# A change to a kernel

A Trainium2 kernel in raw Bass. Each change is traced through the code before it is run; then its result is given, and at the end why.

## The inputs

From the reference program:

~~~python
kernel_name = 'mk_vit_tower_d1_tok_img1024_r4_e381e9'
~~~

The reference program's inputs, by name, type and shape:

~~~text
x: float32 [64, 3, 96, 96]
L0_tok_W: float32 [256, 768]
L0_tok_b: float32 [256]
L0_tok_cls_token: float32 [1, 1, 256]
L0_tok_pos_embedding: float32 [1, 37, 256]
L0_attn_Wq: float32 [256, 1024]
L0_attn_bq: float32 [1024]
L0_attn_Wk: float32 [256, 1024]
L0_attn_bk: float32 [1024]
L0_attn_Wv: float32 [256, 1024]
L0_attn_bv: float32 [1024]
L0_attn_Wo: float32 [1024, 256]
L0_attn_bo: float32 [256]
L0_ffn_q_node_w: float32 [15, 256]
L0_ffn_q_node_b: float32 [15]
L0_ffn_q_w1: float32 [16, 256, 64]
L0_ffn_q_b1: float32 [16, 64]
L0_ffn_q_w2: float32 [16, 64, 256]
L0_ffn_q_b2: float32 [16, 256]
L0_ffn_k_node_w: float32 [15, 256]
L0_ffn_k_node_b: float32 [15]
L0_ffn_k_w1: float32 [16, 256, 64]
L0_ffn_k_b1: float32 [16, 64]
L0_ffn_k_w2: float32 [16, 64, 256]
L0_ffn_k_b2: float32 [16, 256]
L0_ffn_v_node_w: float32 [15, 256]
L0_ffn_v_node_b: float32 [15]
L0_ffn_v_w1: float32 [16, 256, 64]
L0_ffn_v_b1: float32 [16, 64]
L0_ffn_v_w2: float32 [16, 64, 256]
L0_ffn_v_b2: float32 [16, 256]
~~~

## The kernel

This version passes the check below. Parts that the changes do not touch are left out, as marked.

~~~python
import concourse.bass as bass
from concourse import mybir
from contextlib import ExitStack
import numpy as np
IMAGES, CHANNELS, SIDE, PATCH, D = 64, 3, 96, 16, 256
PATCHES = (SIDE // PATCH) ** 2
PER_TILE = 3
ROWS = PER_TILE * (PATCHES + 1) + 1
TILES = -(-IMAGES // PER_TILE)
GT = 4
GROUPS = -(-TILES // GT)
TAIL = TILES - GT * (GROUPS - 1)
W = GT * ROWS
KX = CHANNELS * PATCH * PATCH // 128
KD = D // 128
HEADS, HD = 16, 64
PAIRS = HEADS // 2
INNER = HEADS * HD
# ... lines 19 to 27 left out
WT = 2 * GT * KX * ROWS
WQ = WT + 2 * KX * D
WSIZE = 2 * KD * INNER
WK, WV, WO = WQ + WSIZE, WQ + 2 * WSIZE, WQ + 3 * WSIZE
ARENA = WO + WSIZE
W1 = [0, WQ, WV]
W2 = [WSIZE, WK, WO]
STAGE = 1024
NODE_W = -1
PIECES, _at = [], 0
# ... lines 38 to 43 left out
WT_PIECES = 2
HALF_PIECES = 4
P1_PIECES = WT_PIECES + 2 * HALF_PIECES + 1
SLOTS = 4
EARLY = P1_PIECES + 4
CONSTS = 4
CONSTS2 = 5
def first_group(g):
    return isinstance(g, int) and g == 0
def build_program(nc, x, weights, pos, tok, ident, mask, mask_bias, bv, bo, cols, e_mask, b1, b2, steer, out):
    f32, f32r, bf16 = mybir.dt.float32, mybir.dt.float32r, mybir.dt.bfloat16
    ALU, ACT, AX = mybir.AluOpType, mybir.ActivationFunctionType, mybir.AxisListType
    R = ROWS
    HW = GT * R // 2
    with ExitStack() as ctx:
        def sb(name, shape, dt=f32):
            return ctx.enter_context(nc.sbuf_tensor("sb_" + name, shape, dt))
        def sem(name):
            return ctx.enter_context(nc.semaphore(name))
        arena = sb("arena", [128, ARENA], f32r)
# ... lines 64 to 68 left out
        routeT = sb("routeT", [128, W], bf16)
        selT = sb("selT", [128, W], f32r)
        bitsT = sb("bitsT", [128, W], bf16)
# ... lines 72 to 74 left out
        h_all = sb("h_all", [128, TILES, D])
        xn = sb("xn", [R, GT, D])
        q_pad = sb("q_pad", [128, 2, 2, GT, 2, R], f32r)
        k_high = sb("k_high", [128, 2, W], f32r)
        v_sb = sb("v_sb", [128, 2, GT, D])
        s_sb = sb("s_sb", [128, 2, GT, 2 * R])
        bv_sb = sb("bv_sb", [R, INNER])
# ... lines 82 to 86 left out
        cols_sb = sb("cols_sb", [128, 2 * PAIRS + 3])
# ... lines 88 to 95 left out
        rstd2 = sb("rstd2", [R, TILES])
        neg_max = sb("neg_max", [R, GT])
        row_sum = sb("row_sum", [R, GT])
# ... lines 99 to 104 stand in the diff
        soft_in = s_sb[0:R, 0, 0:2, :].rearrange("p a b -> p (a b)")
        probs = s_sb[0:R, 0, 2:4, :].rearrange("p a b -> p (a b)")
        probsT = s_sb[0:R, 1, 0:2, :].rearrange("p a b -> p (a b)")
        v2 = v_sb[0:R, 0, :, :]
        out_sb = v_sb[0:R, 1, :, :]
        banks = [ctx.enter_context(nc.psum_tensor(f"bank{i}", [128, 512], f32)) for i in range(8)]
        ring = banks[0:2]
# ... lines 112 to 118 stand in the diff
        consts2 = sem("consts2")
        pos_ready = sem("pos_ready")
        bias_in = sem("bias_in")
# ... lines 122 to 128 left out
        piece_hi = sem("piece_hi")
        piece_lo = sem("piece_lo")
# ... lines 131 to 143 left out
        v_done = sem("v_done")
        v_ready = sem("v_ready")
        q_done = sem("q_done")
        q_hi = sem("q_hi")
        k_hi = sem("k_hi")
        q_ready = sem("q_ready")
        k_done = sem("k_done")
        k_ready = sem("k_ready")
# ... lines 152 to 156 left out
        wo_done = sem("wo_done")
        h2_ready = sem("h2_ready")
# ... lines 159 to 161 left out
        score_done = sem("score_done")
        bits_ready = sem("bits_ready")
        count_done = sem("count_done")
        route_ready = sem("route_ready")
# ... lines 166 to 184 left out
        def in_w(base, k, c, n, low):
            at = c // 512 * STAGE + k * 512 + c % 512
            return part(base, KD * INNER, low)[:, at:at + n]
        def out_w(base, c, m, n, low):
            return part(base, CH * D, low)[:, c * D + m:c * D + m + n]
        def piece_dst(i, low):
            _, n, dst, size, off = PIECES[i]
            if dst == NODE_W:
                return node_w[:, low, :, :].rearrange("p k n -> p (k n)")
            return part(dst, size, low)[:, off:off + n]
        def slot(i):
# ... lines 196 to 202 stand in the diff
            else:
                at, arrived, turn = (i - EARLY) % 2, staged3, (i - EARLY) // 2 + 1
                dst = (v_stage[:, 1, 0:n], s_stage[:, 0:n])[at]
            return dst, arrived[at], 16 * turn
# ... lines 207 to 214 stand in the diff
                body(g, GT, GT)
            body(GROUPS - 2, GT, TAIL)
            body(GROUPS - 1, TAIL, 0)
        block = ctx.enter_context(nc.Block())
        @block.sync
        def _(sp):
# ... lines 221 to 223 left out
            def load_piece(i):
                at, n, _, _, _ = PIECES[i]
                dst, arrived, _ = slot(i)
                if SLOTS <= i < P1_PIECES:
                    sp.wait_ge(piece_lo, i + 1 - SLOTS)
                if P1_PIECES + 2 <= i < EARLY or i >= EARLY + 2:
                    sp.wait_ge(piece_lo, i - 1)
                sp.dma_start(dst, weights[:, at:at + n]).then_inc(arrived, 16)
# ... lines 232 to 237 left out
            for dst, src in ((pos_sb, pos), (xn[:, 0, :], tok), (id_sb, ident), (cols_sb, cols)):
                sp.dma_start(dst[:, :], src[:, :]).then_inc(consts, 16)
            for i in range(SLOTS, P1_PIECES):
                load_piece(i)
                if i == SLOTS:
                    for dst, src in ((bo_sb, bo), (bv_sb, bv), (mask_sb, mask), (maskb_sb, mask_bias), (steer_sb, steer)):
                        sp.dma_start(dst[:, :], src[:, :]).then_inc(consts2, 16)
# ... lines 245 to 253 left out
            sp.wait_ge(o_done, PAIRS * (2 * (GROUPS - 1) + TAIL // 2))
# ... lines 255 to 265 left out
        def _(pool):
            nc.gpsimd.memset(q_pad[:, :, :, :, :, :].bitcast(f32), 0.0).then_inc(prelude, 1)
            def split_biases():
# ... lines 269 to 271 left out
                pool.wait_ge(piece_lo, P1_PIECES)
# ... lines 273 to 280 left out
                nc.gpsimd.tensor_tensor(b2_all[low, :], b2_raw[low, :], b2_all[low, :].bitcast(f32),
                                        ALU.subtract).then_inc(bias_step, 1)
                pool.wait_ge(bias_step, 2)
                for i in range(3):
# ... lines 285 to 291 left out
                    if i < 2:
                        nc.gpsimd.tensor_tensor(b1_raw, b1_raw, piece, ALU.subtract).then_inc(bias_step, 1)
                        pool.wait_ge(bias_step, 2 * i + 4)
            pool.wait_ge(consts2, 16 * CONSTS2)
            def add_bo(g, nt):
                pool.wait_ge(xn_ready, g + 1)
                h = h_all[0:R, tiles_of(g, 0, nt), :]
                nc.gpsimd.tensor_tensor(h, h, bo_sb[:, :].unsqueeze(1).to_broadcast([R, nt, D]), ALU.add).then_inc(bo_added, 1)
            def x_split_lo(g, half):
                pool.wait_ge(x_hi, 2 * g + half + 1)
                n = 2 * KX * R
                nc.gpsimd.tensor_tensor(arena[:, XLO + half * n:XLO + (half + 1) * n],
                                        x_raw[:, 2 * half:2 * half + 2, :].rearrange("p t n -> p (t n)"),
                                        arena[:, XHI + half * n:XHI + (half + 1) * n].bitcast(f32),
                                        ALU.subtract).then_inc(x_lo, 1)
# ... lines 307 to 316 left out
            add_bo(GROUPS - 1, TAIL)
            def split_piece(i):
                src, arrived, value = slot(i)
                pool.wait_ge(arrived, value)
# ... lines 321 to 326 stand in the diff
                cut = tiles_of(g, 0, nt)
                nc.gpsimd.tensor_tensor(xn[:, 0:nt, :], h_all[0:R, cut, :], mean2[:, cut].unsqueeze(2).to_broadcast([R, nt, D]),
                                        ALU.subtract).then_inc(centred, 1)
                pool.wait_ge(centred, g + 1)
                nc.gpsimd.tensor_tensor(xn[:, 0:nt, :], xn[:, 0:nt, :], rstd2[:, cut].unsqueeze(2).to_broadcast([R, nt, D]),
                                        ALU.mult).then_inc(xn_ready, 1)
            normalise(0, GT)
            per = 2
            at = P1_PIECES
# ... lines 336 to 348 stand in the diff
        @block.scalar
        def _(act):
            def split_hi(i):
                src, arrived, value = slot(i)
                act.wait_ge(arrived, value)
                nc.scalar.activation(piece_dst(i, 0), src, ACT.Copy).then_inc(piece_hi, 1)
            def x_split_hi(g, half):
# ... lines 356 to 359 left out
                nc.scalar.activation(arena[:, XHI + half * n:XHI + (half + 1) * n],
# ... lines 361 to 363 left out
                act.wait_ge(var_ready, g + 1)
                nc.scalar.activation(std[:, 0:nt], mv[:, 0:nt, 1], ACT.Sqrt).then_inc(std_ready, 1)
            def transposed_hi(n, nt):
# ... lines 367 to 384 stand in the diff
                    act.wait_ge(wo_done, PAIRS * g + j - 1)
                for tp in range(nt // 2):
                    act.wait_ge(o_done, 2 * PAIRS * g + nt // 2 * j + tp + 1)
                    for half in range(2):
                        rows = slice(HD * half, HD * (half + 1))
                        src = o_ps[tp][rows, 0:2 * HW].rearrange("p (t h r) -> p t h r", t=2, h=2)
                        last = nc.scalar.activation(
                            pairT[rows, j % 2, 0, tp * HW:(tp + 1) * HW].rearrange("p (t r) -> p t r", r=R),
                            src[:, :, half, :], ACT.Copy)
                    last.then_inc(o_hi, 1)
            for i in (0, 1):
                split_hi(i)
                x_split_hi(0, i)
            for i in range(2, 6):
# ... lines 399 to 420 stand in the diff
            for_groups(act, attention)
            root2(GROUPS - 1, TAIL)
            def hidden_hi(g, nt, s):
# ... lines 424 to 426 left out
                nc.scalar.activation(pairT[:, s % 3, 0, 0:nt * R], hid_ps[s % 3][:, 0:nt * R], ACT.Relu).then_inc(hid_hi, 1)
            def probs_out(g, nt):
                act.wait_ge(pt_done, g + 1)
                nc.scalar.activation(probsT[:, 0:nt * R], ring[1][0:R, 0:nt * R], ACT.Copy).then_inc(pt_ready, 1)
            def ffn(g, nt, nxt, first=False):
# ... lines 432 to 437 stand in the diff
                            for m in range(KD):
                                last = nc.scalar.activation(qT[:, tree, m, 0:nt * R], down[m][:, 0:nt * R], ACT.Copy)
                            last.then_inc(down_q, 1)
                    if s == 2 and not first:
                        exps(g - 1, GT)
                    if s == 5 and not first:
                        probs_out(g - 1, GT)
                    if s == TREES * CH and nxt:
# ... lines 446 to 460 left out
        def _(dve):
            def split_lo(i):
                src, _, _ = slot(i)
                dve.wait_ge(piece_hi, i + 1)
                nc.vector.tensor_tensor(piece_dst(i, 1), src, piece_dst(i, 0).bitcast(f32),
                                        ALU.subtract).then_inc(piece_lo, 1)
            def x_split_lo(g, half):
                dve.wait_ge(x_hi, 2 * g + half + 1)
                n = 2 * KX * R
                nc.vector.tensor_tensor(arena[:, XLO + half * n:XLO + (half + 1) * n],
                                        x_raw[:, 2 * half:2 * half + 2, :].rearrange("p t n -> p (t n)"),
                                        arena[:, XHI + half * n:XHI + (half + 1) * n].bitcast(f32),
                                        ALU.subtract).then_inc(x_lo, 1)
            def embed(g, nt):
# ... lines 475 to 481 stand in the diff
                dve.wait_ge(h_ready, 2 * g + nt // 2)
                nc.vector.memset(bearer[:, 0:1], 0.0)
                for t in range(nt):
                    last = nc.vector.bn_stats(stats[:, t, :], h_all[0:R, tiles_of(g, t, 1), :].rearrange("p t n -> p (t n)"))
                last.then_inc(stat_step, 1)
                dve.wait_ge(stat_step, base + 1)
# ... lines 488 to 491 left out
                dve.wait_ge(stat_step, base + 2)
                nc.vector.tensor_scalar(mv[:, 0:nt, 1], mv[:, 0:nt, 1], EPS, None, ALU.add).then_inc(var_ready, 1)
            def normalise(g, nt):
                dve.wait_ge(std_ready, g + 1)
                nc.vector.reciprocal(rstd[:, 0:nt], std[:, 0:nt]).then_inc(stat_step, 1)
                dve.wait_ge(stat_step, 3 if first_group(g) else 5 * g + 1)
                if not first_group(g):
                    dve.wait_ge(t_done, KD * g)
                for t in range(nt):
                    last = nc.vector.tensor_scalar(xn[:, t, :], h_all[0:R, tiles_of(g, t, 1), :].rearrange("p t n -> p (t n)"),
                                                   mv[:, t, 0:1], rstd[:, t:t + 1], ALU.subtract, ALU.mult)
                last.then_inc(xn_ready, 1)
            def transposed_lo(n, nt):
                for k in range(KD):
# ... lines 506 to 532 stand in the diff
                if j >= 2:
                    dve.wait_ge(o_done, 2 * PAIRS * g + nt // 2 * (j - 1))
                for tp in range(nt // 2):
                    dve.wait_ge(s_done, 2 * PAIRS * g + nt // 2 * j + tp + 1)
                    nc.vector.tensor_tensor(s_sb[0:R, j % 2, 2 * tp:2 * tp + 2, :].rearrange("p t (h r) -> p (t h) r", h=2),
                                            s_ps[tp][0:R, 0:2 * HW].rearrange("p (b r) -> p b r", r=R),
                                            mask_sb[:, :].unsqueeze(1).to_broadcast([R, 4, R]), ALU.mult).then_inc(s_ready, 1)
            def o_evac_lo(g, nt, j):
                for tp in range(nt // 2):
                    dve.wait_ge(o_hi, 2 * PAIRS * g + nt // 2 * j + tp + 1)
                    for half in range(2):
                        rows = slice(HD * half, HD * (half + 1))
                        src = o_ps[tp][rows, 0:2 * HW].rearrange("p (t h r) -> p t h r", t=2, h=2)
                        cut = slice(tp * HW, (tp + 1) * HW)
                        last = nc.vector.tensor_tensor(
                            pairT[rows, j % 2, 1, cut].rearrange("p (t r) -> p t r", r=R), src[:, :, half, :],
                            pairT[rows, j % 2, 0, cut].bitcast(f32).rearrange("p (t r) -> p t r", r=R), ALU.subtract)
                    last.then_inc(o_lo, 1)
            def residual(g, nt):
                dve.wait_ge(wo_done, PAIRS * (g + 1))
                dve.wait_ge(bo_added, g + 1)
                for tp in range(nt // 2):
                    h = h_all[0:R, tiles_of(g, 2 * tp, 2), :]
                    nc.vector.tensor_tensor(h, wo_acc[tp][0:R, :].rearrange("p (t n) -> p t n", t=2), h, ALU.add).then_inc(h2_ready, 1)
            def moments2(g, nt):
                dve.wait_ge(h2_ready, 2 * g + nt // 2)
# ... lines 559 to 562 left out
                base = 5 * g + (6 if nt == GT else 3)
                dve.wait_ge(stat_step, base + 1)
# ... lines 565 to 568 left out
                dve.wait_ge(stat_step, base + 2)
                nc.vector.tensor_copy(mean2[:, tiles_of(g, 0, nt)], mv[:, 0:nt, 0])
                nc.vector.tensor_scalar(var2[:, tiles_of(g, 0, nt)], mv[:, 0:nt, 1], EPS, None, ALU.add).then_inc(var2_ready, 1)
# ... lines 572 to 577 stand in the diff
            for i in (2, 3):
                split_lo(i)
            dve.wait_ge(consts, 16 * CONSTS)
            nc.vector.tensor_tensor(pos_sb[:, :], pos_sb[:, :], xn[:, 0, :], ALU.add).then_inc(pos_ready, 1)
# ... lines 582 to 634 stand in the diff
                                               pairT[:, s % 3, 0, 0:nt * R].bitcast(f32), ALU.max, ALU.subtract).then_inc(hid_lo, 1)
            def softmax_in(g, nt):
                dve.wait_ge(att_done, g + 1)
                nc.vector.scalar_tensor_tensor(soft_in[:, 0:nt * R].rearrange("p (t r) -> p t r", r=R),
                                               ring[0][0:R, 0:nt * R].rearrange("p (t r) -> p t r", r=R), float(D) ** -0.5,
                                               maskb_sb[:, :].unsqueeze(1).to_broadcast([R, nt, R]),
                                               ALU.mult, ALU.add).then_inc(soft_step, 1)
# ... lines 642 to 646 left out
            def finish(g, nt):
# ... lines 648 to 650 left out
                if not first_group(g):
                    dve.wait_ge(stored, 16 * g)
                for tp in range(nt // 2):
                    dve.wait_ge(av_done, 2 * g + tp + 1)
                    for t in (2 * tp, 2 * tp + 1):
                        last = nc.vector.scalar_tensor_tensor(out_sb[:, t, :], ring[tp][0:R, t % 2 * D:(t % 2 + 1) * D],
                                                              row_inv[:, t:t + 1],
# ... lines 658 to 665 stand in the diff
                        hidden_lo(g, nt, s)
                    if s == 1 and not first:
                        softmax_in(g - 1, GT)
                    if s == 7 and not first:
                        finish(g - 1, GT)
                    if s == TREES * CH and nxt:
                        transposed_lo(GROUPS + g + 1, nxt)
# ... lines 673 to 682 left out
            ffn(GROUPS - 2, GT, TAIL)
            ffn(GROUPS - 1, TAIL, 0)
            softmax_in(GROUPS - 1, TAIL)
            finish(GROUPS - 1, TAIL)
        @block.tensor
        def _(pe):
            def embed(g, nt):
                for t in range(nt):
# ... lines 691 to 699 stand in the diff
                        last.then_inc(tok_done, 1)
            def turn(n, nt):
                pe.wait_ge(xn_ready, n + 1)
                for k in range(KD):
                    for t in range(nt):
# ... lines 705 to 734 stand in the diff
                for t in range(nt):
                    if t % 2 == 0:
                        if j:
                            pe.wait_ge(s_ready, 2 * PAIRS * g + nt // 2 * (j - 1) + t // 2 + 1)
                    for n, (a, b) in enumerate(PRODUCTS):
                        last = nc.tensor.matmul(s_ps[t // 2][0:R, t % 2 * 2 * R:(t % 2 + 1) * 2 * R],
                                                (k_low if a else k_high)[:, j % 2, t * R:(t + 1) * R],
# ... lines 742 to 745 left out
            def mix(g, nt, j):
                pe.wait_ge(v_ready, PAIRS * g + nt // 2 * (j // 2 + 1))
# ... lines 748 to 757 left out
            def project_out(g, nt, j):
                pe.wait_ge(o_lo, 2 * PAIRS * g + nt // 2 * (j + 1))
                if j == 0 and not first_group(g):
                    pe.wait_ge(h2_ready, 2 * g)
                for t in range(nt):
                    for n, (a, b) in enumerate(PRODUCTS):
                        last = nc.tensor.matmul(wo_acc[t // 2][0:R, t % 2 * D:(t % 2 + 1) * D],
                                                pairT[:, j % 2, a, t * R:(t + 1) * R], out_w(WO, j, 0, D, b),
                                                start=(j == 0 and n == 0 and t % 2 == 0),
# ... lines 767 to 772 stand in the diff
                    for a, b in PRODUCTS:
                        last = nc.tensor.matmul(side[:, 0:nt * R], node_w[:, a, k, :], xT[:, b, k, 0:nt * R],
                                                start=(n == 0), stop=(n == 5))
                        n += 1
                last.then_inc(score_done, 1)
            def path_counts(g, nt):
                pe.wait_ge(bits_ready, g + 1)
                nc.tensor.matmul(ring[1][:, 0:nt * R], steer_sb[:, 0:128], bitsT[:, 0:nt * R],
# ... lines 781 to 830 stand in the diff
                    pe.wait_ge(hid_lo, 3 * CH * g + s - 2)
                elif not first_group(g):
                    pe.wait_ge(hid_lo, 3 * CH * g)
                n = 0
                for k in range(KD):
                    for a, b in PRODUCTS:
                        nc.tensor.matmul(hid_ps[s % 3][:, 0:nt * R], in_w(W1[tree], k, 128 * c, 128, a),
                                         xT[:, b, k, 0:nt * R], start=(n == 0), stop=False)
                        n += 1
                if s == 0:
                    pe.wait_ge(route_ready, 2 * g + 2)
# ... lines 842 to 877 left out
            def turn_probs(g, nt):
                pe.wait_ge(exp_ready, g + 1)
                for t in range(nt):
                    last = nc.tensor.transpose(ring[1][0:R, t * R:(t + 1) * R], probs[:, t * R:(t + 1) * R], id_sb[0:R, 0:R])
                last.then_inc(pt_done, 1)
            def weigh(g, nt):
                pe.wait_ge(pt_ready, g + 1)
                pe.wait_ge(down_v, g + 1)
                for t in range(nt):
                    last = nc.tensor.matmul(ring[t // 2][0:R, t % 2 * D:(t % 2 + 1) * D], probsT[:, t * R:(t + 1) * R],
# ... lines 888 to 896 stand in the diff
                    if first and s % CH == 0 and s < TREES * CH:
# ... lines 898 to 903 stand in the diff
                        pe.wait_ge(route_ready, 2 * g + 2)
                        turn_probs(g - 1, GT)
                    if s == 7 and not first:
                        weigh(g - 1, GT)
                    if s == TREES * CH and nxt:
                        if not first:
                            pe.wait_ge(out_ready, 2 * g)
                        turn(GROUPS + g + 1, nxt)
# ... lines 912 to 1006 left out
~~~

## The check

Each version is built for the chip and then run in the instruction-level simulator with its race detector on. The run must end, and the outputs must be finite and agree with the reference within bounds. A version can fail by a data race, a semaphore race, a deadlock, NaN or inf, wrong values, a read of memory that it has not written, or a refusal by the build. The simulator fills memory that was never written with NaN and refuses most reads of bytes that still belong to an earlier tile.

## Change 1, to the kernel above

~~~diff
--- before.py
+++ after.py
@@ -99,6 +99,7 @@
         row_inv = sb("row_inv", [R, GT])
         h_stage = h_all[:, 3 * GT:5 * GT, :].rearrange("p t n -> p (t n)")
         k_low = pairT[:, 2, :, :]
+        first_stage = h_all[:, GT:5 * GT, :].rearrange("p t n -> p (t n)")
         v_stage = v_sb[:, :, :, :].rearrange("p a t n -> p a (t n)")
         s_stage = s_sb[:, :, :, :].rearrange("p a t n -> p (a t n)")
         qT = x_flat[:, 0:2 * KD * W].rearrange("p (z k w) -> p z k w", z=2, k=KD)
@@ -112,7 +113,7 @@
         wo_acc = banks[2:4]
         s_ps = banks[4:6]
         o_ps = banks[6:8]
-        hid_ps = banks[2:5]
+        hid_ps = [banks[4], banks[3], banks[2]]
         down = banks[5:7]
         side = banks[7]
         consts = sem("consts")
@@ -196,7 +197,7 @@
             n = PIECES[i][1]
             if i < P1_PIECES:
                 at, arrived, turn = i % SLOTS, staged, i // SLOTS + 1
-                dst = v_stage[:, at, 0:n] if at < 2 else h_stage[:, (at - 2) * STAGE:(at - 2) * STAGE + n]
+                dst = first_stage[:, at * STAGE:at * STAGE + n]
             elif i < EARLY:
                 at, arrived, turn = (i - P1_PIECES) % 2, staged2, (i - P1_PIECES) // 2 + 1
                 dst = x_flat[:, at * STAGE:at * STAGE + n]
@@ -207,8 +208,17 @@
         PRODUCTS = [(0, 0), (0, 1), (1, 0)]
         def tiles_of(g, lo, n):
             return bass.ds(g * GT + lo, n)
-        def bank_of(nt, pair):
-            return pair if nt == GT else 1
+        def embed_bank(nt, tp):
+            return ring[tp if nt == GT else 1]
+        def v_bank(nt, quarter, tp):
+            if nt == GT:
+                return ring[tp]
+            return wo_acc[1] if quarter else ring[1]
+        def qk_banks(nt, j):
+            return (s_ps[1], o_ps[1]) if nt < GT and j % 2 else (ring[0], ring[1])
+        def late_pieces(g, j):
+            i = P1_PIECES - 5 + j - 1
+            return (i,) if first_group(g) and j <= 5 else ()
         def for_groups(eng, body):
             body(0, GT, GT)
             with eng.Fori(1, GROUPS - 2) as g:
@@ -321,6 +331,10 @@
                 nc.gpsimd.tensor_copy(piece_dst(i, 0), src).then_inc(piece_hi, 1)
                 pool.wait_ge(piece_hi, i + 1)
                 nc.gpsimd.tensor_tensor(piece_dst(i, 1), src, piece_dst(i, 0).bitcast(f32), ALU.subtract).then_inc(piece_lo, 1)
+            def split_piece_lo(i):
+                src, _, _ = slot(i)
+                pool.wait_ge(piece_hi, i + 1)
+                nc.gpsimd.tensor_tensor(piece_dst(i, 1), src, piece_dst(i, 0).bitcast(f32), ALU.subtract).then_inc(piece_lo, 1)
             def normalise(g, nt):
                 pool.wait_ge(rstd2_ready, g + 1)
                 pool.wait_ge(t_done, KD * (GROUPS + g))
@@ -336,13 +350,8 @@
             pool.wait_ge(tok_done, 2 * (GROUPS - 1) + TAIL // 2)
             for i in range(at, at + 2 * per):
                 split_piece(i)
-            pool.wait_ge(q_done, PAIRS * GROUPS)
-            pool.wait_ge(k_done, PAIRS * GROUPS)
-            for i in range(at + 2 * per, at + 5 * per):
-                split_piece(i)
-            pool.wait_ge(wo_done, PAIRS * GROUPS)
-            for i in range(at + 5 * per, at + 6 * per):
-                split_piece(i)
+            for i in range(at + 2 * per, at + 6 * per):
+                split_piece_lo(i)
             with pool.Fori(1, GROUPS - 1) as g:
                 normalise(g, GT)
             normalise(GROUPS - 1, TAIL)
@@ -367,18 +376,19 @@
                 for k in range(KD):
                     act.wait_ge(t_done, KD * n + k + 1)
                     nc.scalar.activation(xT[:, 0, k, 0:nt * R], ring[k][:, 0:nt * R], ACT.Copy).then_inc(xT_hi, 1)
-            def qk_evac_hi(g, nt, j):
+            def q_evac_hi(g, nt, j):
                 act.wait_ge(q_done, PAIRS * g + j + 1)
                 if j >= 2:
                     act.wait_ge(s_done, 2 * PAIRS * g + nt // 2 * (j - 1))
                 for half in range(2):
                     rows = slice(HD * half, HD * (half + 1))
                     last = nc.scalar.activation(q_pad[rows, 0, j % 2, 0:nt, half, :],
-                                                ring[0][rows, 0:nt * R].rearrange("p (t r) -> p t r", r=R),
+                                                qk_banks(nt, j)[0][rows, 0:nt * R].rearrange("p (t r) -> p t r", r=R),
                                                 ACT.Identity, bias=cols_sb[rows, j:j + 1])
                 last.then_inc(q_hi, 1)
+            def k_evac_hi(g, nt, j):
                 act.wait_ge(k_done, PAIRS * g + j + 1)
-                nc.scalar.activation(k_high[:, j % 2, 0:nt * R], ring[1][:, 0:nt * R], ACT.Identity,
+                nc.scalar.activation(k_high[:, j % 2, 0:nt * R], qk_banks(nt, j)[1][:, 0:nt * R], ACT.Identity,
                                      bias=cols_sb[:, PAIRS + j:PAIRS + j + 1]).then_inc(k_hi, 1)
             def o_evac_hi(g, nt, j):
                 if j >= 2:
@@ -399,22 +409,29 @@
                 split_hi(i)
             root(0, GT)
             transposed_hi(0, GT)
-            for i in range(6, P1_PIECES):
-                split_hi(i)
+            q_evac_hi(0, GT, 0)
+            k_evac_hi(0, GT, 0)
             def attention(g, nt, nxt):
-                for j in range(PAIRS + 3):
+                for j in range(1, PAIRS + 3):
                     if j < PAIRS:
-                        qk_evac_hi(g, nt, j)
+                        q_evac_hi(g, nt, j)
+                        k_evac_hi(g, nt, j)
+                    for i in late_pieces(g, j):
+                        split_hi(i)
                     if j in (1, 2) and 2 * (j - 1) < nxt:
                         x_split_hi(g + 1, j - 1)
-                    if j == 3 and not first_group(g):
-                        root2(g - 1, GT)
-                    if j == 6 and nxt:
+                    if j == 7 and nxt:
                         root(g + 1, nxt)
                     if j == 8:
                         transposed_hi(g + 1, nxt or GT)
                     if 2 <= j < PAIRS + 2:
                         o_evac_hi(g, nt, j - 2)
+                    if j == 3 and not first_group(g):
+                        root2(g - 1, GT)
+                    if j == PAIRS + 1 and nxt:
+                        q_evac_hi(g + 1, nxt, 0)
+                    if j == PAIRS + 2 and nxt:
+                        k_evac_hi(g + 1, nxt, 0)
             def root2(g, nt):
                 act.wait_ge(var2_ready, g + 1)
                 nc.scalar.activation(std2[:, tiles_of(g, 0, nt)], var2[:, tiles_of(g, 0, nt)], ACT.Sqrt).then_inc(std2_ready, 1)
@@ -432,6 +449,12 @@
                 for s in range(TREES * CH + 2):
                     if s < TREES * CH:
                         hidden_hi(g, nt, s)
+                    if first and s % 2 == 0 and EARLY + s // 2 < len(PIECES):
+                        if s == 0:
+                            act.wait_ge(q_done, PAIRS * GROUPS)
+                            act.wait_ge(k_done, PAIRS * GROUPS)
+                            act.wait_ge(wo_done, PAIRS * GROUPS)
+                        split_hi(EARLY + s // 2)
                     for tree in range(2):
                         if s == CH * (tree + 1) + 1:
                             act.wait_ge(down_done, 3 * CH * g + CH * (tree + 1))
@@ -475,7 +498,7 @@
                 for tp in range(nt // 2):
                     dve.wait_ge(tok_done, 2 * g + tp + 1)
                     nc.vector.tensor_tensor(h_all[0:R, tiles_of(g, 2 * tp, 2), :],
-                                            ring[bank_of(nt, tp)][0:R, :].rearrange("p (t n) -> p t n", t=2),
+                                            embed_bank(nt, tp)[0:R, :].rearrange("p (t n) -> p t n", t=2),
                                             pos_sb[:, :].unsqueeze(1).to_broadcast([R, 2, D]), ALU.add).then_inc(h_ready, 1)
             def moments(g, nt):
                 base = 0 if first_group(g) else 5 * g - 2
@@ -506,27 +529,27 @@
                     dve.wait_ge(xT_hi, KD * n + k + 1)
                     nc.vector.tensor_tensor(xT[:, 1, k, 0:nt * R], ring[k][:, 0:nt * R],
                                             xT[:, 0, k, 0:nt * R].bitcast(f32), ALU.subtract).then_inc(xT_lo, 1)
-            def v_evac(g, nt, quarter):
+            def v_evac(g, nt, quarter, tp):
                 if quarter >= 2:
                     dve.wait_ge(o_done, 2 * PAIRS * g + nt // 2 * (2 * quarter - 2))
-                for tp in range(nt // 2):
-                    dve.wait_ge(v_done, PAIRS * g + nt // 2 * quarter + tp + 1)
-                    nc.vector.tensor_tensor(v_sb[0:R, quarter % 2, 2 * tp:2 * tp + 2, :],
-                                            ring[bank_of(nt, tp)][0:R, :].rearrange("p (t n) -> p t n", t=2),
-                                            bv_sb[:, quarter * D:(quarter + 1) * D].unsqueeze(1).to_broadcast([R, 2, D]),
-                                            ALU.add).then_inc(v_ready, 1)
-            def qk_evac_lo(g, nt, j):
+                dve.wait_ge(v_done, PAIRS * g + nt // 2 * quarter + tp + 1)
+                nc.vector.tensor_tensor(v_sb[0:R, quarter % 2, 2 * tp:2 * tp + 2, :],
+                                        v_bank(nt, quarter, tp)[0:R, :].rearrange("p (t n) -> p t n", t=2),
+                                        bv_sb[:, quarter * D:(quarter + 1) * D].unsqueeze(1).to_broadcast([R, 2, D]),
+                                        ALU.add).then_inc(v_ready, 1)
+            def q_evac_lo(g, nt, j):
                 dve.wait_ge(q_hi, PAIRS * g + j + 1)
                 for half in range(2):
                     rows = slice(HD * half, HD * (half + 1))
                     last = nc.vector.scalar_tensor_tensor(q_pad[rows, 1, j % 2, 0:nt, half, :],
-                                                          ring[0][rows, 0:nt * R].rearrange("p (t r) -> p t r", r=R),
+                                                          qk_banks(nt, j)[0][rows, 0:nt * R].rearrange("p (t r) -> p t r", r=R),
                                                           cols_sb[rows, j:j + 1],
                                                           q_pad[rows, 0, j % 2, 0:nt, half, :].bitcast(f32),
                                                           ALU.add, ALU.subtract)
                 last.then_inc(q_ready, 1)
+            def k_evac_lo(g, nt, j):
                 dve.wait_ge(k_hi, PAIRS * g + j + 1)
-                nc.vector.scalar_tensor_tensor(k_low[:, j % 2, 0:nt * R], ring[1][:, 0:nt * R],
+                nc.vector.scalar_tensor_tensor(k_low[:, j % 2, 0:nt * R], qk_banks(nt, j)[1][:, 0:nt * R],
                                                cols_sb[:, PAIRS + j:PAIRS + j + 1], k_high[:, j % 2, 0:nt * R].bitcast(f32),
                                                ALU.add, ALU.subtract).then_inc(k_ready, 1)
             def s_evac(g, nt, j):
@@ -572,6 +595,15 @@
             def invert2(g, nt):
                 dve.wait_ge(std2_ready, g + 1)
                 nc.vector.reciprocal(rstd2[:, tiles_of(g, 0, nt)], std2[:, tiles_of(g, 0, nt)]).then_inc(rstd2_ready, 1)
+            def route_bits(g, nt):
+                dve.wait_ge(score_done, g + 1)
+                nc.vector.tensor_scalar(bitsT[:, 0:nt * R], side[:, 0:nt * R], cols_sb[:, 2 * PAIRS:2 * PAIRS + 1], 0.0,
+                                        ALU.add, ALU.is_ge).then_inc(bits_ready, 1)
+            def route(g, nt):
+                for n, (dst, src) in enumerate(((routeT, ring[1]), (selT, side))):
+                    dve.wait_ge(count_done, 2 * g + n + 1)
+                    nc.vector.tensor_scalar(dst[:, 0:nt * R], src[:, 0:nt * R], cols_sb[:, 2 * PAIRS + 1 + n:2 * PAIRS + 2 + n],
+                                            None, ALU.is_ge).then_inc(route_ready, 1)
             for i in (0, 1):
                 split_lo(i)
                 x_split_lo(0, i)
@@ -582,53 +614,62 @@
             dve.wait_ge(pos_ready, 1)
             embed(0, GT)
             moments(0, GT)
-            for i in (4, 5):
-                split_lo(i)
             normalise(0, GT)
+            split_lo(4)
             transposed_lo(0, GT)
-            for i in range(6, P1_PIECES):
-                split_lo(i)
+            split_lo(5)
             dve.wait_ge(consts2, 16 * CONSTS2)
-            dve.wait_ge(piece_lo, P1_PIECES)
+            for tp in range(2):
+                v_evac(0, GT, 0, tp)
+            q_evac_lo(0, GT, 0)
+            k_evac_lo(0, GT, 0)
             def attention(g, nt, nxt):
-                for j in range(PAIRS + 3):
+                for j in range(1, PAIRS + 3):
                     if j < PAIRS:
                         if j % 2 == 0:
-                            v_evac(g, nt, j // 2)
+                            for tp in range(nt // 2):
+                                v_evac(g, nt, j // 2, tp)
                         if j == 5 and nxt:
-                            if not first_group(g):
+                            if first_group(g):
+                                dve.wait_ge(piece_lo, P1_PIECES - 2)
+                            else:
                                 dve.wait_ge(bias_rows, 16 * 3 * TREES)
                             embed(g + 1, nxt)
-                        qk_evac_lo(g, nt, j)
-                    if j == 0 and not first_group(g):
+                        q_evac_lo(g, nt, j)
+                        k_evac_lo(g, nt, j)
+                    if j == 8:
+                        transposed_lo(g + 1, nxt or GT)
+                    if j < PAIRS + 1:
+                        s_evac(g, nt, j - 1)
+                    for i in late_pieces(g, j):
+                        split_lo(i)
+                    if j == 1 and not first_group(g):
                         residual(g - 1, GT)
+                    if j == 7 and nxt:
+                        normalise(g + 1, nxt)
+                    if j == PAIRS + 1 and nxt:
+                        v_evac(g + 1, nxt, 0, 0)
+                    elif j == PAIRS + 1:
+                        route_bits(0, GT)
+                    if 2 <= j < PAIRS + 2:
+                        o_evac_lo(g, nt, j - 2)
+                    if j == PAIRS + 1 and nxt:
+                        q_evac_lo(g + 1, nxt, 0)
+                    if j == PAIRS + 2 and nxt:
+                        if nxt == GT:
+                            v_evac(g + 1, nxt, 0, 1)
+                        k_evac_lo(g + 1, nxt, 0)
                     if j == 2 and not first_group(g):
                         moments2(g - 1, GT)
                     if j == 4 and not first_group(g):
                         invert2(g - 1, GT)
-                    if j == 8:
-                        transposed_lo(g + 1, nxt or GT)
-                    if 1 <= j < PAIRS + 1:
-                        s_evac(g, nt, j - 1)
-                    if 2 <= j < PAIRS + 2:
-                        o_evac_lo(g, nt, j - 2)
-                    if j == 5 and nxt:
+                    if j == 6 and nxt:
                         moments(g + 1, nxt)
-                    if j == 6 and nxt:
-                        normalise(g + 1, nxt)
             for_groups(dve, attention)
+            route(0, GT)
             residual(GROUPS - 1, TAIL)
             moments2(GROUPS - 1, TAIL)
             invert2(GROUPS - 1, TAIL)
-            def route_bits(g, nt):
-                dve.wait_ge(score_done, g + 1)
-                nc.vector.tensor_scalar(bitsT[:, 0:nt * R], side[:, 0:nt * R], cols_sb[:, 2 * PAIRS:2 * PAIRS + 1], 0.0,
-                                        ALU.add, ALU.is_ge).then_inc(bits_ready, 1)
-            def route(g, nt):
-                for n, (dst, src) in enumerate(((routeT, ring[1]), (selT, side))):
-                    dve.wait_ge(count_done, 2 * g + n + 1)
-                    nc.vector.tensor_scalar(dst[:, 0:nt * R], src[:, 0:nt * R], cols_sb[:, 2 * PAIRS + 1 + n:2 * PAIRS + 2 + n],
-                                            None, ALU.is_ge).then_inc(route_ready, 1)
             def hidden_lo(g, nt, s):
                 dve.wait_ge(hid_hi, 3 * CH * g + s + 1)
                 nc.vector.scalar_tensor_tensor(pairT[:, s % 3, 1, 0:nt * R], hid_ps[s % 3][:, 0:nt * R], 0.0,
@@ -658,8 +699,6 @@
                                                               h_all[0:R, tiles_of(g, t, 1), :].rearrange("p t n -> p (t n)"),
                                                               ALU.mult, ALU.add)
                     last.then_inc(out_ready, 1)
-            route_bits(0, GT)
-            route(0, GT)
             def ffn(g, nt, nxt, first=False):
                 for s in range(TREES * CH + 2):
                     if s < TREES * CH:
@@ -691,9 +730,11 @@
                     if t % 2 == 0:
                         pe.wait_ge(x_lo, 2 * g + t // 2 + 1)
                     for k in range(KX):
+                        if first_group(g) and t == 0 and k * D % STAGE == 0:
+                            pe.wait_ge(piece_lo, k * D // STAGE + 1)
                         for n, (a, b) in enumerate(PRODUCTS):
                             at = (XLO if a else XHI) + t * KX * R + k * R
-                            last = nc.tensor.matmul(ring[bank_of(nt, t // 2)][0:R, t % 2 * D:(t % 2 + 1) * D], arena[:, at:at + R],
+                            last = nc.tensor.matmul(embed_bank(nt, t // 2)[0:R, t % 2 * D:(t % 2 + 1) * D], arena[:, at:at + R],
                                                     tok_w(k, b), start=(k == n == 0), stop=(k == KX - 1 and n == 2),
                                                     skip_group_check=True)
                     if t % 2:
@@ -705,30 +746,41 @@
                         last = nc.tensor.transpose(ring[k][:, t * R:(t + 1) * R], xn[:, t, k * 128:(k + 1) * 128],
                                                    id_sb[0:R, 0:R])
                     last.then_inc(t_done, 1)
-            def values(g, nt, quarter):
+            def values(g, nt, quarter, tp):
+                bank = v_bank(nt, quarter, tp)
                 if quarter == 0:
                     pe.wait_ge(xT_lo, KD * (g + 1))
-                for t in range(nt):
-                    bank = bank_of(nt, t // 2)
-                    if t % 2 == 0 and quarter:
-                        pe.wait_ge(k_ready if bank else q_ready, PAIRS * g + 2 * quarter)
+                elif nt == GT:
+                    pe.wait_ge(k_ready if tp else q_ready, PAIRS * g + 2 * quarter)
+                elif quarter == 1:
+                    pe.wait_ge(h2_ready, 2 * g)
+                else:
+                    pe.wait_ge(v_ready, PAIRS * g + quarter)
+                for t in (2 * tp, 2 * tp + 1):
                     n = 0
                     for k in range(KD):
                         for a, b in PRODUCTS:
-                            last = nc.tensor.matmul(ring[bank][0:R, t % 2 * D:(t % 2 + 1) * D],
+                            last = nc.tensor.matmul(bank[0:R, t % 2 * D:(t % 2 + 1) * D],
                                                     xT[:, a, k, t * R:(t + 1) * R], in_w(WV, k, quarter * D, D, b),
                                                     start=(n == 0), stop=(n == 5), skip_group_check=True)
                             n += 1
-                    if t % 2:
-                        last.then_inc(v_done, 1)
-            def project(g, nt, j, bank, base, done):
+                last.then_inc(v_done, 1)
+            def project(nt, j, which, base, done):
+                bank = qk_banks(nt, j)[which]
                 n = 0
                 for k in range(KD):
                     for a, b in PRODUCTS:
-                        last = nc.tensor.matmul(ring[bank][:, 0:nt * R], in_w(base, k, 128 * j, 128, a),
+                        last = nc.tensor.matmul(bank[:, 0:nt * R], in_w(base, k, 128 * j, 128, a),
                                                 xT[:, b, k, 0:nt * R], start=(n == 0), stop=(n == 5))
                         n += 1
                 last.then_inc(done, 1)
+            def project_q0(g, nt):
+                if nt == GT:
+                    pe.wait_ge(v_ready, PAIRS * g + 1)
+                project(nt, 0, 0, WQ, q_done)
+            def project_k0(g, nt):
+                pe.wait_ge(v_ready, PAIRS * g + nt // 2)
+                project(nt, 0, 1, WK, k_done)
             def scores(g, nt, j):
                 pe.wait_ge(q_ready, PAIRS * g + j + 1)
                 pe.wait_ge(k_ready, PAIRS * g + j + 1)
@@ -767,6 +819,8 @@
                                                 stop=(j == PAIRS - 1 and n == 2), skip_group_check=True)
                 last.then_inc(wo_done, 1)
             def node_scores(g, nt):
+                if first_group(g):
+                    pe.wait_ge(piece_lo, P1_PIECES)
                 pe.wait_ge(xT_lo, KD * (GROUPS + g + 1))
                 n = 0
                 for k in range(KD):
@@ -781,50 +835,76 @@
                                  start=True, stop=True).then_inc(count_done, 1)
                 nc.tensor.matmul(side[:, 0:nt * R], steer_sb[:, 128:256], bitsT[:, 0:nt * R],
                                  start=True, stop=True).then_inc(count_done, 1)
-            pe.wait_ge(piece_lo, WT_PIECES)
             embed(0, GT)
             pe.wait_ge(consts, 16 * CONSTS)
             turn(0, GT)
             pe.wait_ge(prelude, 1)
+            pe.wait_ge(piece_lo, WT_PIECES + 1)
+            for tp in range(2):
+                values(0, GT, 0, tp)
+            pe.wait_ge(piece_lo, WT_PIECES + 2)
+            project_q0(0, GT)
+            pe.wait_ge(piece_lo, WT_PIECES + 3)
+            project_k0(0, GT)
             def attention(g, nt, nxt):
-                for j in range(PAIRS + 3):
-                    if first_group(g) and j in (0, PAIRS // 2):
-                        pe.wait_ge(piece_lo, WT_PIECES + (HALF_PIECES if j else 0) + 3)
+                for j in range(1, PAIRS + 3):
+                    if first_group(g) and j == PAIRS // 2:
+                        pe.wait_ge(piece_lo, WT_PIECES + HALF_PIECES + 3)
                     if first_group(g) and j in (3, 3 + PAIRS // 2):
                         pe.wait_ge(piece_lo, WT_PIECES + (HALF_PIECES if j > 3 else 0) + 4)
                     if j < PAIRS:
                         if j % 2 == 0:
-                            values(g, nt, j // 2)
+                            for tp in range(nt // 2):
+                                values(g, nt, j // 2, tp)
                         if j == 5 and nxt:
                             pe.wait_ge(q_ready, PAIRS * g + j)
                             pe.wait_ge(k_ready, PAIRS * g + j)
                             embed(g + 1, nxt)
-                        if j % 2 == 0 and nt == GT:
+                        if nt < GT:
+                            if j >= 2:
+                                pe.wait_ge(q_ready, PAIRS * g + j - 1)
+                        elif j % 2 == 0:
                             pe.wait_ge(v_ready, PAIRS * g + j + 1)
                         elif j == 5 and nxt == GT:
                             pe.wait_ge(h_ready, 2 * (g + 1) + 1)
-                        elif j:
+                        else:
                             pe.wait_ge(q_ready, PAIRS * g + j)
-                        project(g, nt, j, 0, WQ, q_done)
-                        if j % 2 == 0:
-                            pe.wait_ge(v_ready, PAIRS * g + nt // 2 * (j // 2 + 1))
+                        project(nt, j, 0, WQ, q_done)
+                        if j == 1 and not first_group(g):
+                            project_out(g - 1, GT, PAIRS - 1)
+                        if nt < GT:
+                            if j >= 2:
+                                pe.wait_ge(k_ready, PAIRS * g + j - 1)
+                        elif j % 2 == 0:
+                            pe.wait_ge(v_ready, PAIRS * g + j + 2)
                         elif j == 5 and nxt:
                             pe.wait_ge(h_ready, 2 * (g + 1) + nxt // 2)
                         else:
                             pe.wait_ge(k_ready, PAIRS * g + j)
-                        project(g, nt, j, 1, WK, k_done)
+                        project(nt, j, 1, WK, k_done)
                     if j == 8:
                         pe.wait_ge(q_ready, PAIRS * (g + 1))
                         pe.wait_ge(k_ready, PAIRS * (g + 1))
                         turn(g + 1, nxt or GT)
-                    if 1 <= j < PAIRS + 1:
+                    if j < PAIRS + 1:
                         scores(g, nt, j - 1)
+                    if j == PAIRS + 1 and nxt:
+                        values(g + 1, nxt, 0, 0)
+                    elif j == PAIRS + 1:
+                        node_scores(0, GT)
                     if 2 <= j < PAIRS + 2:
                         mix(g, nt, j - 2)
-                    if j >= 3:
+                    if j == PAIRS + 1 and nxt:
+                        project_q0(g + 1, nxt)
+                    if 3 <= j < PAIRS + 2:
                         project_out(g, nt, j - 3)
+                    if j == PAIRS + 2 and nxt:
+                        if nxt == GT:
+                            values(g + 1, nxt, 0, 1)
+                        project_k0(g + 1, nxt)
             for_groups(pe, attention)
-            pe.wait_ge(h2_ready, 2 * (GROUPS - 1) + TAIL // 2)
+            path_counts(0, GT)
+            project_out(GROUPS - 1, TAIL, PAIRS - 1)
             def up(g, nt, s):
                 tree, c = s // CH, s % CH
                 if s >= 3:
@@ -888,9 +968,6 @@
                                             v2[:, t, :], start=True, stop=True, skip_group_check=True)
                     if t % 2:
                         last.then_inc(av_done, 1)
-            pe.wait_ge(piece_lo, P1_PIECES)
-            node_scores(0, GT)
-            path_counts(0, GT)
             pe.wait_ge(bias_rows, 16 * 3 * TREES)
             def ffn(g, nt, nxt, first=False):
                 for s in range(TREES * CH + 2):
@@ -898,6 +975,8 @@
                         pe.wait_ge(piece_lo, P1_PIECES + (s // CH) * 4 + 2)
                     if first and s % CH == 2 and s < TREES * CH:
                         pe.wait_ge(piece_lo, P1_PIECES + (s // CH) * 4 + 4)
+                    if first and s == 2:
+                        pe.wait_ge(h2_ready, 2 * (GROUPS - 1) + TAIL // 2)
                     if s < TREES * CH:
                         up(g, nt, s)
                     if s == 5 and not first:
~~~

### Trace

**Step 1. Hunks in order.**
- Names: `first_stage` over h_all tiles 4..19; `hid_ps` becomes banks 4, 3, 2.
- `slot`: pieces 0..10 stage in `first_stage`, no longer in v_sb.
- Helpers: `embed_bank`, `v_bank`, `qk_banks`, `late_pieces`.
- Pool: `split_piece_lo`; pieces 15..22 lose their high copy and the waits on `q_done`, `k_done`, `wo_done`.
- ACT: q and k evacuations are split; group g+1's j=0 work moves to the end of group g; pieces 6..10 are late; in the first `ffn`, `split_hi(EARLY + s // 2)` increments `piece_hi`.
- DVE: the same reordering, with `moments` at j=6, `normalise` at j=7, and `route_bits` and `route` earlier.
- PE: per-tp `values`, `project_q0`, `project_k0`, the last `project_out` in the next group, `node_scores` in the tail, and a wait on `h2_ready` at s=2.

Constants: ROWS 112, TILES 22, GROUPS 6, TAIL 2, KX 6, KD 2, P1_PIECES 11, EARLY 15. Six pairs from `at` give 23 pieces; the `part` sizes give CH 8.

**Step 2. Staging in h_all.** The view holds 16*256 = 4096 columns, four slots of 1024. Slot 0 (tiles 4..7) holds pieces 0, 4, 8. Does embed(1) overwrite piece 8? DVE splits pieces 6, 7, 8, 9 at j=1..4, and `dve.wait_ge(piece_lo, P1_PIECES - 2)` at j=5 demands 9, so pieces 0..8 have been read. Slots 2 and 3 lie at tiles 12..19, where `h_stage` put them before.

**Step 3. Weights against PE.** `late_pieces` gives i = 5 + j: 6..10 for j=1..5. PE at j=4 needs `piece_lo` 9; piece 8 is split at DVE j=3, behind s_evac(2), which needs only PE j=3. At j=7 PE needs 10; piece 9 is split at j=4. The start needs 3, 4, 5, and DVE does pieces 4 and 5 before its first v_evac. No cycle appears. The order of V, Q, K, O in PIECES is in omitted lines.

**Step 4. Pool in group 0.** `split_biases` waits for `piece_lo` 11, and piece 10 is split at DVE j=5 after embed(1), which needs Pool's x_lo for group 1. If Pool called split_biases before x_split_lo(1), it would deadlock. The call is in omitted lines, so nothing is concluded.

**Step 5. Ring banks, full group.** At j=9 values(g+1, tp 0) fills ring[0] after `xT_lo`; project_q0 waits for `v_ready` 8(g+1)+1. At j=10 tp 1 fills ring[1] and project_k0 waits for +2. DVE does v_evac, q_evac_lo, v_evac, k_evac_lo in that order. A middle trip, j=2: values waits for q_ready and k_ready 8g+2, then projection waits for v_ready 8g+3 and 8g+4, which are quarter 1's two increments. The counts agree.

**Step 6. Tail banks.** With nt=2, odd j uses banks 5 and 7. At j=1, is bank 7 still being read by o_evac(4,7)? `project_out(g - 1, GT, PAIRS - 1)` waits for o_lo 64+16 = 80 before the k projection, which closes it. Bank 5 rests on mix's s_ready wait, in omitted lines. Quarter 1 goes to bank 3 after h2_ready 10, the end of residual(4). Quarter 2 waits for v_ready 42, quarters 0 and 1. At j=3 the q wait is 42, j=1's evacuation.

**Step 7. End of attention.** node_scores writes bank 7 after scores(5,7) has waited for k_ready 48. path_counts waits for bits_ready. Bank 4 is first for hidden work; bank 2 waits for `h2_ready` 11 at s=2, so residual(5) has read it. stat_step keeps its order: 3 after group 0, then moments(1) and normalise(1) to 6, then moments2(0) from base 6.

**Step 8. FFN weights: destinations.** Pieces 15..18 overwrite WQ and WK, 19..22 WV and WO. ACT waits for q_done, k_done and wo_done 48 at s=0, and Pool's low half follows `piece_hi`, so the WAR is covered. PE issues the last project_out before ffn, so those waits can be met. Loads from 17 on need piece_lo i-1, which Pool supplies. No deadlock.

**Step 9. Who increments `piece_hi`?** ACT does 0..10, Pool does 11..14 in `split_piece`, ACT does 15..22. Pool starts after piece_lo 11, so the first handover is ordered. The second is the question: must ACT's increment for piece 15 follow Pool's waits `pool.wait_ge(piece_hi, i + 1)` for i=13 (14) and i=14 (15)?

ACT comes to split_hi(15) at s=0, after hidden_hi(0). PE's up at s=0 follows only `piece_lo, P1_PIECES + 2` = 13, meaning pieces 11 and 12 are finished. The wait for 15 stands at `s % CH == 2`, after s=0. ACT's q_done, k_done and wo_done come from PE and say nothing of Pool's waits for 14 and 15.

The arrival of load 15 is the other route. Load 14 waits for `piece_lo` i-1 = 13; load 15 has no such wait, since the condition is `i >= EARLY + 2`. SP's o_done wait concerns PE. So the printed lines order only pieces 11 and 12 ahead of ACT.

With Pool late, piece_hi stands at 13, ACT raises it to 14, and Pool's wait for piece 13 passes while its own tensor_copy may be unfinished. The Trainium skill says a Pool instruction does not hold back the next one, so that wait is the fence. Before the change Pool alone incremented here; the removed copies carried the order. SP lines 255 to 265 are omitted and could add a wait.

**Step 10. Remaining places.** piece_lo passes from DVE to Pool behind 11, in order. s_stage meets softmax_in only after PE's piece_lo 23 in the first ffn. qT in x_flat follows piece_lo 15 at s=2.

**Step 11. Weighing.** Buffers and banks close where printed. The one unordered pair is ACT's increment of `piece_hi` for piece 15 against Pool's waits for 14 and 15. In usual timing Pool finishes long before, so values would be right, but a detector working by order should report it. The forecast is a semaphore race, with the omitted SP lines and the place of split_biases as the doubts.

Verdict before the run: it fails with a semaphore race (chance of passing: 36 in 100).

### Result

The version failed with a semaphore race.

~~~text
SemaphoreRace: Activation (I-846) increments semaphore 117:piece_hi from 15 to 16 and is not ordered after Pool (I-242)'s wait for it >= 14, which can be met by Pool (I-240) (incremented it to 14) and also by this update: on hardware the wait may pass after either.
~~~

## Trying a fix

Step 9 found this fault: Activation I-846, raising `piece_hi` from 15 to 16, is the `split_hi` of piece 15; Pool I-242's wait for 14 is piece 13's. ACT must follow Pool's waits for 14 and 15; `piece_lo` at `EARLY` proves both.

~~~diff
--- before.py
+++ after.py
@@ -455,4 +455,5 @@
                             act.wait_ge(k_done, PAIRS * GROUPS)
                             act.wait_ge(wo_done, PAIRS * GROUPS)
+                            act.wait_ge(piece_lo, EARLY)
                         split_hi(EARLY + s // 2)
                     for tree in range(2):
~~~

Pool raises `piece_lo` to 15 only after its wait for `piece_hi` 15, so ACT's later increments are ordered after both waits. No cycle appears: Pool's pieces 11 to 14 need `tok_done` and their loads, none of which needs ACT's piece 15, and Pool's next increment of `piece_lo` follows ACT's wait. The main risk is a second fault later in the first `ffn`, or an ordering in omitted lines, that the stopped run did not reach. Chance of passing: 80 in 100.

The patched version passed the check.

The pass confirms that the added wait cures the reported race; the patched version was not run on a chip. It adds slightly more order than needed: the try's "ACT must follow Pool's waits for 14 and 15" is too strong, since following the increments that they count would do. ACT now also waits for piece 14's low half.

## Why change 1 failed

An increment that a wait did not count is safe when ordered after the wait, or after the increments that the wait counted; ACT's was neither, as the message shows. Before the change Pool alone raised `piece_hi` for pieces 11 to 22, in its program order. Chip harm is unclear: the early-passed wait guards Pool's copy and subtraction over the same bytes, and the Trainium skill's stale-read warning concerns partitions written by a different core.

The trace in hindsight. The forecast was right, and step 9 decided it, through the 13 that PE's first hidden product needs and the missing wait on load 15. The message names the first of the two waits that the step listed.

Step 9's "Pool starts after piece_lo 11" does not depend on `split_biases`, whose call is omitted. Pool's printed wait on `tok_done` before piece 11 gives the same order, through PE's `q_ready` wait before its last embed and DVE's program order.

Step 6 is wrong that bank 5 rests on omitted lines. In group 4, `project_k0` waits for `v_ready` 41, which DVE's `v_evac` for group 5 raises after s_evac(4,7) in its program order, so the bank has been read before PE writes it at j=1.

Step 4 left the place of that call open; the patched version passes, so it made no fault that the check found. The report settles the doubt about the omitted SP lines: they add no order that closes this race.

To carry over. When a change moves some increments of a shared counter to another engine, check each moved increment against every `wait_ge` on that counter that does not count it but that it could help meet in place of a counted increment: the increment must be ordered after the wait, or after the increments which the wait counts, and not merely late in usual timing.
